# A change to a kernel

A Trainium2 kernel in raw Bass. Each change is traced through the code before it is run; then its result is given, and at the end why.

## The inputs

From the reference program:

~~~python
kernel_name = 'mk_hybrid_d1_jaxref_r4_37da21'
~~~

The reference program's inputs, by name, type and shape:

~~~text
L0_attn_a_x: float32 [2, 2048, 256]
L0_attn_a_Wqkv: float32 [256, 192]
L0_attn_a_Wout: float32 [64, 256]
L0_attn_a_bout: float32 [256]
L0_attn_b_Wq: float32 [256, 256]
L0_attn_b_bq: float32 [256]
L0_attn_b_Wk: float32 [256, 256]
L0_attn_b_bk: float32 [256]
L0_attn_b_Wv: float32 [256, 256]
L0_attn_b_bv: float32 [256]
L0_attn_b_Wo: float32 [256, 256]
L0_attn_b_bo: float32 [256]
L0_ffn_ln_gamma: float32 [256]
L0_ffn_ln_beta: float32 [256]
L0_ffn_abel_w: float32 [256, 256]
L0_ffn_abel_b: float32 [256]
L0_ffn_moe_gate_w: float32 [256, 8]
L0_ffn_moe_gate_b: float32 [8]
L0_ffn_ew1: float32 [8, 256, 512]
L0_ffn_eb1: float32 [8, 512]
L0_ffn_ew2: float32 [8, 512, 256]
L0_ffn_eb2: float32 [8, 256]
L0_ffn_gens: float32 [3, 256, 256]
L0_ffn_gc_w: float32 [512, 1]
L0_ffn_gc_b: float32 [1]
~~~

## The kernel

This version passes the check below. Parts that the changes do not touch are left out, as marked.

~~~python
from collections import namedtuple
from contextlib import ExitStack
import concourse.bass as bass
from concourse import mybir
F32, F32R, BF16, I32 = mybir.dt.float32, mybir.dt.float32r, mybir.dt.bfloat16, mybir.dt.int32
ACT, ALU, AX = mybir.ActivationFunctionType, mybir.AluOpType, mybir.AxisListType
P = 128
EPS = 1e-5
BANK = 512
LOWEST = -3.0e38
Stage = namedtuple("Stage", "sync gpsimd vector scalar tensor norm early_rows turn_rows statistics")
def build(nc, d, out):
    B, N, C = d["L0_attn_a_x"].shape
    HD = d["L0_attn_a_Wout"].shape[0]
    E, _, H = d["L0_ffn_ew1"].shape
    NROT = d["L0_ffn_gens"].shape[0]
    HEADS = 8
    DH = HD // HEADS
    T = B * N
    NT = T // P
    BT = N // P
    KC = C // P
    HC = H // P
    GT = BANK // P
    NG = NT // GT
    SLOTS = 2 * T // P + E - 1
    REGION = T + P
    CW = C + 2
    WORK = 7168
# ... lines 30 to 34 left out
    with ctx:
# ... lines 36 to 38 left out
        def sem(name):
            taken.append(nc.alloc_semaphore(name))
            return taken[-1]
# ... lines 42 to 58 left out
        ew2 = sb("ew2", [P, HC, E, C])
# ... lines 60 to 73 left out
        ident = sb("ident", [P, P])
# ... lines 75 to 91 left out
        work = sb("work", [P, WORK])
        bank = ctx.enter_context(nc.psum_tensor("bank", [P, 8, BANK], F32))
        xg = nc.dram_tensor("slots_in", (E * REGION + P, CW), F32).ap()
        yg = nc.dram_tensor("results", (2 * T + 2 * P * DUMPS, CW), F32).ap()
        low1 = nc.dram_tensor("low1", (E, P, KC * H), F32).ap()
        low2 = nc.dram_tensor("low2", (E, P, HC * C), F32).ap()
# ... lines 98 to 103 stand in the diff
                self.flat, self.at = flat, 0
            def take(self, *shape, dt=F32, rows=P):
                n = 1
                for s in shape:
                    n *= s
                w = n if dt in (F32, I32) else (n + 1) // 2
                v = self.flat[0:rows, self.at:self.at + w]
                self.at += w
                assert self.at <= self.flat.shape[1], self.at
                if dt != F32:
                    v = v.bitcast(dt)
                if len(shape) == 2:
                    v = v.rearrange("p (a b) -> p a b", a=shape[0])
                if len(shape) == 3:
                    v = v.rearrange("p (a b c) -> p a b c", a=shape[0], b=shape[1])
                return v
# ... lines 120 to 123 left out
        wqkv = flat(ab)[:, NT * C - KC * 3 * HD:].rearrange("p (c n) -> p c n", c=KC)
# ... lines 125 to 130 stand in the diff
            return bank[:, b:b + n, :].rearrange("p a b -> p (a b)")
        def copy(eng, o, i, scale=1.0):
            return eng.activation(o, i, ACT.Copy, scale=scale)
        def raised(eng, o, i):
            return eng.activation(o, i, ACT.Copy, bias=1.0)
        def weights():
            a = Arena(flat(xh))
# ... lines 138 to 170 left out
            w_small, w_ew, w_gens, w_proj = sem("w_small"), sem("w_ew"), sem("w_gens"), sem("w_proj")
            zero_ok, zeroed = sem("zero_ok"), sem("blank_tile")
            consts, iotas, order = sem("consts"), sem("iotas"), sem("pool_order")
            drift_ok, ew1_ps, ew1_ok, abw_ps, rows_ok = sem("drift"), sem("ew1_ps"), sem("ew1_centred"), sem("abw_ps"), sem("bias_rows")
            dve = sem("dve_order")
            g_mx, g_row, g_top, g_all, A_ok, AT_ps, AT_ok = sem("g_mx"), sem("g_row"), sem("g_top"), sem("g_all"), sem("A_ok"), sem("AT_ps"), sem("AT_ok")
            horner_ps, X_ok, s_ok = sem("horner_ps"), sem("X_ok"), sem("s_ok")
            A2_ps, A2_ok, A3_ps, A3_ok, A3T_ps, A3T_ok = (sem("A2_ps"), sem("A2_ok"), sem("A3_ps"), sem("A3_ok"),
                                                          sem("A3T_ps"), sem("A3T_ok"))
            poly_ok, b_ok = sem("poly_ok"), sem("b_ok")
            sq_T, ET_ok, sq_Y = sem("sq_T"), sem("ET_ok"), sem("sq_Y")
            rot_T, rot_TS, rot_Y, rot_ok = sem("rot_T"), sem("rot_TS"), sem("rot_Y"), sem("rot_ok")
            eb2_T, eb2_TS, eb2_Y = sem("eb2_T"), sem("eb2_TS"), sem("eb2_Y")
            at_ps, at_ok, vb_ok = sem("at_ps"), sem("at_ok"), sem("vb_ok")
            POLY = 4
# ... lines 186 to 189 left out
            with nc.Block() as block:
                @block.sync
                def _(sp):
# ... lines 193 to 211 left out
                    for q in range(4):
                        ts = slice(q * NT // 4, (q + 1) * NT // 4)
                        sp.dma_start(xs[:, ts, :], d["L0_attn_a_x"].rearrange("b (n p) c -> p (b n) c", p=P)[:, ts, :]
                                     ).then_inc(x_in, 16)
                    sp.dma_start(wqkv, d["L0_attn_a_Wqkv"].rearrange("(c p) n -> p c n", p=P)).then_inc(x_in, 16)
                    sp.dma_start(wout[:], d["L0_attn_a_Wout"]).then_inc(x_in, 16)
                    for b in range(B):
                        sp.dma_start(ctxm[HD:HD + 1, b, :], d["L0_attn_a_bout"].rearrange("(o n) -> o n", o=1)).then_inc(x_in, 16)
# ... lines 220 to 231 left out
                def _(pool):
# ... lines 233 to 246 left out
                    pool.iota(zi, pattern=[[0, 1]], base=2 * T + 2 * P * (DUMPS - 1), channel_multiplier=2).then_inc(iotas, 1)
                    pool.iota(ji, pattern=[[1, SLOTS]], base=0, channel_multiplier=0).then_inc(iotas, 1)
                    then(pool.memset(ident[:], 0.0))
                    select(ident[:], [[-1, P]], 0, 1, ALU.not_equal, 1.0).then_inc(consts, 1)
# ... lines 251 to 400 left out
                def _(pe):
# ... lines 402 to 415 left out
                    pe.transpose(bank[0:1, 7, 0:P], gmx, ident[:]).then_inc(g_row, 1)
# ... lines 417 to 436 left out
                    done = NROT * (POLY - 1)
                    s = pe.value_load(sqi[0:1, 0:1], min_val=1, max_val=24)
                    with pe.Fori(0, s) as i:
                        for m in range(NROT):
                            pe.wait_ge(X_ok, i * NROT + (done + m + 1))
# ... lines 442 to 445 left out
                    pe.wait_ge(X_ok, s * NROT + (done + NROT))
# ... lines 447 to 454 left out
                    pe.wait_ge(w_ew, 16 * (KC + HC))
# ... lines 456 to 489 left out
        def after(eng, semaphore, value):
            if not isinstance(value, int) or value >= 1:
                eng.wait_ge(semaphore, value)
        class Norm:
            def __init__(self, name, arena, ring=2):
# ... lines 495 to 501 left out
                self.stats_ok, self.sums_ok = sem(name + "_stats"), sem(name + "_sums")
                self.var_ok, self.arg_ok, self.root_ok = sem(name + "_var"), sem(name + "_arg"), sem(name + "_root")
            def statistics(self, v, n, tiles):
# ... lines 505 to 510 left out
                v.tensor_tensor(dif, st[:, :, 1], st[:, :, 4], ALU.subtract).then_inc(self.sums_ok, 1)
# ... lines 512 to 519 left out
            def roots(self, pool, n, many=1):
                u = n % self.ring
                at = slice(u * 2 * GT, (u + many) * 2 * GT)
                pool.wait_ge(self.arg_ok, 2 * (n + many))
                pool.tensor_tensor(self.roots_[:, at], self.args[:, at], mhalf[:, 0:1].to_broadcast([P, many * 2 * GT]), ALU.pow).then_inc(self.root_ok, 1)
        class Order:
            def __init__(self, name):
                self.semaphore, self.count = sem(name), 0
            def count_one(self, ins):
                self.count += 1
                ins.then_inc(self.semaphore, 1)
            def settle(self, eng):
                eng.wait_ge(self.semaphore, self.count)
# ... lines 533 to 538 left out
        either = route.take(2 * SLOTS)
# ... lines 540 to 542 left out
        def context():
# ... lines 544 to 552 left out
            nb_ok, ln_ok, lnT_ps, lnT_ok = sem("a_nb"), sem("a_ln"), sem("a_lnT_ps"), sem("a_lnT")
            kvq_ps, vq_ok, kmax_ok, ksh_ok = sem("a_kvq_ps"), sem("a_vq"), sem("a_kmax"), sem("a_kshift")
            kexp_ok, ksum_ok, k_ok, ctx_ps = sem("a_kexp"), sem("a_ksum"), sem("a_k"), sem("a_ctx_ps")
# ... lines 556 to 562 stand in the diff
            rest1 = [fa.take(KC, H) for _ in range(2)]
            rest2 = [fa.take(HH, C) for _ in range(4)]
            high1_ok, rest1_ok, ew1_ok, rest2_ok = sem("high1"), sem("rest1"), sem("ew1"), sem("rest2")
# ... lines 566 to 592 stand in the diff
                    pool.wait_ge(ones_ok, 1)
# ... lines 594 to 596 left out
                def _(v):
                    def rest_first(e):
                        v.wait_ge(high1_ok, KC * (e + 1))
                        after(v, st1[e % 2], 16 * (e // 2))
                        for c in range(KC):
                            v.tensor_tensor(rest1[e % 2][:, c], ew1[:, c, e, :], high1[e % 2][:, c], ALU.subtract).then_inc(rest1_ok, 1)
                    def rest_second(n):
                        e, hs = half(n)
                        v.wait_ge(fold_ok, n + 1)
                        after(v, st2[n % 4], 16 * (n // 4))
                        v.tensor_tensor(rest2[n % 4], bank[:, FY[n % 2], :].rearrange("p (h c) -> p h c", h=HH), ew2[:, hs, e, :],
                                        ALU.subtract).then_inc(rest2_ok, 1)
# ... lines 609 to 619 left out
                    v.wait_ge(x_in, 16 * 8)
# ... lines 621 to 627 stand in the diff
                            h, u = g - 1, (g - 1) % 2
# ... lines 629 to 635 left out
                            v.tensor_tensor(k4, kps, cols(kmax.rearrange("p (t h) -> p t h", t=GT), DH), ALU.subtract
# ... lines 637 to 639 left out
                            v.wait_ge(ksum_ok, 2 * h + 1)
# ... lines 641 to 647 stand in the diff
                        v.tensor_tensor(cm[b], bank[0:HD, 6, b * HD:(b + 1) * HD], hmask[:], ALU.mult).then_inc(cm_ok, 1)
                @block.scalar
                def _(act):
                    def turn(n):
                        act.wait_ge(fold_T, n + 1)
                        after(act, fold_Y, n - 1)
                        copy(act, ew2T[n % 2].rearrange("p c h -> p (c h)"), bank[:, 2, :]).then_inc(fold_TS, 1)
                    def high_first(e, o, signal):
                        for c in range(KC):
                            copy(act, f32r(o[:, c]), ew1[:, c, e, :]).then_inc(signal, 1)
                    def folded(n):
                        e, hs = half(n)
                        act.wait_ge(fold_Y, n + 1)
                        copy(act, f32r(ew2[:, hs, e, :]), bank[:, FY[n % 2], :].rearrange("p (h c) -> p h c", h=HH)).then_inc(fold_ok, 1)
                    for g in range(NG + 1):
                        if g < NG:
                            u = g % 2
# ... lines 665 to 675 stand in the diff
                            after(act, ctx_ps, h - 1)
                            copy(act, qT[0:HD, h * BANK:(h + 1) * BANK], bank[0:HD, 5, :]).then_inc(vq_ok, 1)
                            act.wait_ge(ksh_ok, h + 1)
# ... lines 679 to 686 stand in the diff
                    for b in range(B):
                        act.wait_ge(m_ps, b + 1)
                        copy(act, ctxm[0:HD, b, :], bank[0:HD, b, 0:C], HD ** -0.5).then_inc(m_ok, 1)
# ... lines 690 to 710 stand in the diff
                            pe.wait_ge(ln_ok, GT * (g + 1))
                            after(pe, lnT_ok, g)
                            for c in range(KC):
                                for t in range(GT):
# ... lines 715 to 721 stand in the diff
                            after(pe, ksh_ok, h)
# ... lines 723 to 727 left out
                            for c in range(KC):
                                last = pe.matmul(bank[0:HD, 5, :], wqkv[:, c, 0:HD], lnT[u][:, c, :],
# ... lines 730 to 737 stand in the diff
                            pe.wait_ge(k_ok, h + 1)
                            pe.wait_ge(vq_ok, 2 * (h + 1))
                            for t in range(GT):
                                last = pe.matmul(bank[0:HD, 6, b * HD:(b + 1) * HD], vs[u][:, t, :],
# ... lines 742 to 749 stand in the diff
        def mixture(r):
            at = T if r == 0 else T - 2 * KC * BANK
            xT = Arena(work[:, at:at + 2 * KC * BANK])
            xT = [xT.take(KC, BANK) for _ in range(2)]
            bias = Arena(work[:, at:at + E * C]).take(E, C)
            a = Arena(work[:, (T + 2 * KC * BANK if r == 0 else SMALL):WORK - ROUTE])
# ... lines 756 to 766 left out
            rt = Arena(work[:, 0:T if r == 0 else at])
            prod = rt.take(C, dt=BF16)
            ones, total = rt.take(NT), rt.take(E)
            done = rt.take(E, dt=I32)
            z, gate, shut = ([rt.take(GT) for _ in range(2)] for _ in range(3))
            zz, gw2 = ([rt.take(GT, 2) for _ in range(2)] for _ in range(2))
            BYP = GT - 1
            dg = Arena(work[:, T - 2 * 3 * BYP * P:T])
            assert rt.at <= T - 2 * 3 * BYP * P
            dg = [dg.take(3 * BYP, P) for _ in range(2)]
# ... lines 777 to 782 stand in the diff
            xr = [x.take(CW) for _ in range(RING)]
            xrT = [rows[:, u, :, 0:KC * P] for u in range(2)]
            hid = [x.take(H) for _ in range(2)]
            hidT = [rows[:, u, :, KC * P:] for u in range(2)]
            yr = [x.take(CW) for _ in range(RING)]
            junk = x.take(C)
# ... lines 789 to 799 stand in the diff
            run_ok, d_ok, ed_ok = s("run"), s("d"), s("ed")
            zab_ok = s("zab")
            lg_ps = s("logits_ps")
            tables_ok, padded, scat = s("tables"), s("padded"), s("scattered")
# ... lines 804 to 818 stand in the diff
                dg_ok, mix_ps, last_ok = s("diagonals"), s("mix_ps"), s("last_tile")
# ... lines 820 to 822 left out
            TURNS = (SLOTS - 1 - FIRST) // PASS
            HALF = GT // 2
            assert GT == 4
            TAIL = FIRST + TURNS * PASS
# ... lines 827 to 833 stand in the diff
                with eng.Fori(0, TURNS) as i:
                    run([(i * PASS + k, k % RING, i * ROUNDS + k // RING) for k in range(FIRST, FIRST + PASS)])
                run([(j, j % RING, j // RING) for j in range(TAIL, SLOTS)])
            def is_last(j):
                return isinstance(j, int) and j == SLOTS - 1
            def statistics(v, g):
                if r == 0:
                    for h in range(2):
                        v.wait_ge(att_ps, 2 * g + h + 1)
                        x2 = xs[:, g * GT + 2 * h:g * GT + 2 * h + 2, :].rearrange("p t c -> p (t c)")
                        v.tensor_tensor(x2, x2, bank[:, h, :], ALU.add).then_inc(x1_ok, 1)
                    v.wait_ge(x1_ok, 2 * (g + 1))
# ... lines 846 to 860 left out
            def vector(v):
# ... lines 862 to 871 left out
                def choose(g):
# ... lines 873 to 878 left out
                    v.tensor_scalar(xh[:, tiles(g), C + 1], i1, float(E), None, ALU.add).then_inc(rows_ok, 1)
# ... lines 880 to 882 left out
                    v.tensor_tensor(dtop[:, tiles(g)], m2, m1, ALU.subtract).then_inc(d_ok, 1)
# ... lines 884 to 897 left out
                def dense_gate(g):
                    v.wait_ge(gelu_ok, g + 1)
                    for t in range(g * GT, (g + 1) * GT):
# ... lines 901 to 906 stand in the diff
                if r == 0:
                    statistics(v, 0)
                    statistics(v, 1)
                    v.wait_ge(x_in, STORED)
# ... lines 911 to 915 left out
                for g in range(NG):
# ... lines 917 to 925 left out
                    if g >= 1:
# ... lines 927 to 932 stand in the diff
                v.tensor_copy(tails, ends).then_inc(tables_ok, 1)
# ... lines 934 to 936 left out
                then(v.tensor_tensor_scan(tincl, ones[:, 0:E], ntile, 0.0, ALU.mult, ALU.add))
                sx = cols(sidx[:], E - 1)
                then(v.tensor_tensor(cmpt, sx, tincl[:, 0:E - 1].unsqueeze(1).to_broadcast([P, SLOTS, E - 1]), ALU.is_ge))
                then(v.tensor_reduce(texpf, cmpt, AX.X, ALU.add))
                v.tensor_copy(texp, texpf).then_inc(tables_ok, 1)
                then(v.tensor_tensor(weight, cmpt, ntile[:, 0:E - 1].unsqueeze(1).to_broadcast([P, SLOTS, E - 1]), ALU.mult))
                then(v.tensor_reduce(row, weight, AX.X, ALU.add))
                then(v.tensor_tensor(row, sidx[:], row, ALU.subtract))
                then(v.tensor_scalar(tf, texpf, float(REGION), float(-E * REGION), ALU.mult, ALU.add))
                then(v.scalar_tensor_tensor(row, row, float(P), tf, ALU.mult, ALU.add))
                then(v.tensor_scalar(used, sidx[:], tincl[:, E - 1:E], None, ALU.is_lt))
# ... lines 948 to 964 stand in the diff
                    b = k % RING
                    after(v, y_st[b], 16 * turn)
# ... lines 967 to 992 stand in the diff
                        results_part(j - 1, (k - 1) % RING, turn if k >= 1 else turn - 1)
                        gate_part(j - 1, k - 1)
                    if not is_last(j):
                        route_back(j + 1, k + 1, turn + (k + 1) // RING)
# ... lines 997 to 1046 left out
            def gpsimd(pool):
# ... lines 1048 to 1060 left out
                pool.wait_ge(tables_ok, TROW)
                pool.wait_ge(padded, 16 * E)
                pool.wait_ge(scat, 16 * 2 * NT)
                def fetch(j):
                    at = pool.value_load(trow[0:1, j:j + 1], min_val=0, max_val=E * REGION)
                    pool.dma_start(xr[j % RING], xg[bass.ds(at, P), :]).then_inc(x_ld[j % RING], 16)
                for j in range(RING):
# ... lines 1068 to 1077 stand in the diff
                def spill(g):
                    sp.wait_ge(res_ok, GT * (g + 1))
# ... lines 1080 to 1082 left out
                def fetch_weights(e):
# ... lines 1084 to 1086 left out
                    sp.dma_start(low1_in[:, e].rearrange("p c h -> p (c h)"), low1[e]).then_inc(low_ld, 16)
                    sp.dma_start(low2_in[:, e].rearrange("p h c -> p (h c)"), low2[e]).then_inc(low_ld, 16)
                    if r == 1:
                        sp.dma_start(ew2[:, :, e, :], high2[e].rearrange("p (h c) -> p h c", h=HC)).then_inc(low_ld, 16)
                if r == 0:
# ... lines 1092 to 1114 stand in the diff
                for k in range(RING):
                    sp.wait_ge(y_st[k], 16 * len(range(k, SLOTS, RING)))
# ... lines 1117 to 1119 left out
                y = yg[0:2 * T, :].rearrange("(t p k) c -> p t (k c)", p=P, k=2)
# ... lines 1121 to 1124 left out
                if r == 1:
                    o = out.rearrange("b (n p) c -> p (b n) c", p=P)
                    for g in range(NG):
                        sp.wait_ge(x2_ok, 2 * (g + 1))
                        sp.wait_ge(last_ok, 3 * (g + 1))
# ... lines 1130 to 1135 stand in the diff
                        after(act, ab_ps, g - 1)
                        raised(act, xT[g % 2].rearrange("p c n -> p (c n)"), psum(2, 2)).then_inc(xT_ok, 1)
# ... lines 1138 to 1143 left out
                        copy(act, lg[g % 2], logits).then_inc(lg_ok, 1)
                    if g >= 1:
# ... lines 1146 to 1167 stand in the diff
                for g in range(NG) if r == 1 else ():
# ... lines 1169 to 1185 left out
            def tensor(pe):
                def attend(g):
                    after(pe, x1_ok, 2 * g)
                    for t in range(GT):
                        last = pe.matmul(bank[:, t // 2, (t % 2) * C:(t % 2 + 1) * C],
                                         qT[:, (g * GT + t) * P:(g * GT + t + 1) * P], ctxm[:, g * B // NG, :],
# ... lines 1192 to 1197 stand in the diff
                    return last
                def route(g):
                    pe.wait_ge(xT_ok, g + 1)
                    after(pe, lg_ok, g)
                    for t in range(GT):
                        last = times(logits[:, t, :], g, t, slice(C, C + E))
# ... lines 1204 to 1226 left out
                for g in range(NG + 1):
# ... lines 1228 to 1237 left out
                    if g >= 2:
# ... lines 1239 to 1244 stand in the diff
                pe.wait_ge(xT_ok, NG)
                pe.wait_ge(gelu_ok, NG)
# ... lines 1247 to 1253 stand in the diff
                                         min_val=0, max_val=E - 1)
                def split(o, rows, chunks, high, low, stop):
# ... lines 1256 to 1259 left out
                        last = pe.matmul(o, lo, f32r(high(c)), start=False, stop=(stop and c == chunks[-1]))
# ... lines 1261 to 1287 stand in the diff
                    return split(o, hidT[k % 2], some, lambda c: ew2[:, c, bass.ds(e, 1), :],
                                 lambda c: low2_in[:, bass.ds(e, 1), c, :], some[-1] == HC - 1)
                def down_second(j, k, e):
                    down_part(k, e, range(HC // 2, HC)).then_inc(dn_ps, 1)
# ... lines 1292 to 1328 left out
        def attention(after_it):
# ... lines 1330 to 1351 left out
            y_ld = [sem(f"b_results_loaded{k}") for k in range(3)]
            z_ok, ez_ok, gate_ok, x2_ok = sem("b_z"), sem("b_ez"), sem("b_gate"), sem("b_x2")
            nb_ok, ln_ok, lnT_ps = sem("b_nb"), sem("b_ln"), sem("b_lnT_ps")
            whigh_ok, wlow_ok = sem("b_whigh"), sem("b_wlow")
            khigh_ok, klow_ok, qhigh_ok, vhigh_ok, phigh_ok = (sem("b_khigh"), sem("b_klow"), sem("b_qhigh"), sem("b_vhigh"),
                                                               sem("b_phigh"))
            q_ps, v_ps, q_ok, v_ok = sem("b_q_ps"), sem("b_v_ps"), sem("b_q"), sem("b_v")
            sc_ps, max_ok, exp_ok = sem("b_sc_ps"), sem("b_max"), sem("b_exp")
            pT_ps, pT_ok, pv_ok, inv_ok, x3_ok = sem("b_pT_ps"), sem("b_pT"), sem("b_pv"), sem("b_inv"), sem("b_x3")
# ... lines 1361 to 1363 left out
            at = {x: k for k, x in enumerate(chunks)}
# ... lines 1365 to 1402 left out
            def vector(v):
# ... lines 1404 to 1425 left out
                def gather(g, half):
                    y, a = y_at[place(g)], ab_at[place(g)]
                    some = range(half * GT // 2, (half + 1) * GT // 2)
                    done = 3 * (GT * g + half * GT // 2)
# ... lines 1430 to 1627 left out
            def tensor(pe):
# ... lines 1629 to 1678 left out
                def turn(n, c):
                    k = at[n, c]
                    after(pe, pT_ok, k - 1)
                    for q in range(blocks(n, c)):
                        last = pe.transpose(bank[:, 4 + k % 2, q * P:(q + 1) * P],
                                            prob[n % 2][:, (c * GT + q) * P:(c * GT + q + 1) * P], ident[:])
                    last.then_inc(pT_ps, 1)
# ... lines 1686 to 1696 left out
                def weigh_row(n):
                    turned = n % BT // GT + 1
# ... lines 1699 to 1745 left out
        weights()
# ... lines 1747 to 1752 stand in the diff
            @block.sync
# ... lines 1754 to 1798 left out
~~~

## The check

Each version is built for the chip and then run in the instruction-level simulator with its race detector on. The run must end, and the outputs must be finite and agree with the reference within bounds. A version can fail by a data race, a semaphore race, a deadlock, NaN or inf, wrong values, a read of memory that it has not written, or a refusal by the build. The simulator fills memory that was never written with NaN and refuses most reads of bytes that still belong to an earlier tile. The race detector takes semaphore waits and drains, with what follows from them, as order. Queue order serves between TensorE's matmuls and transposes, except in the row-tile case below; on another engine it does not order a compute instruction's write after an earlier compute instruction's read, whatever the distance. It also counts as data races, when nothing orders them, two engines on one PSUM bank and 32-partition quadrant, reads included; two matmuls from different row tiles of one tiling mode into one bank and quadrant; and two Pool instructions in which different Q7 cores both read or both write the same 16 partitions, the cores being counted from each operand's start partition. A wait on an engine's compute instruction covers its earlier compute instructions. Most reads of SBUF or PSUM bytes last written under another tensor's name are refused, padding included.

## Change 1, to the kernel above

~~~diff
--- before.py
+++ after.py
@@ -98,6 +98,7 @@
         high2 = nc.dram_tensor("high2", (E, P, HC * C), F32).ap()
         xs_out = nc.dram_tensor("residual", (NG, P, GT * C), F32).ap()
         ab_out = nc.dram_tensor("dense", (NG, P, GT * C), F32).ap()
+        turning = nc.dram_tensor("rotation", (P, KC * C), F32).ap()
         x_in = sem("x_in")
         class Arena:
             def __init__(self, flat):
@@ -125,6 +126,23 @@
         R = flat(xh)[:, 0:KC * C].rearrange("p (c j) -> p c j", c=KC)
         def cols(view, bc):
             return view.unsqueeze(len(view.shape)).to_broadcast(list(view.shape) + [bc])
+        HH = HC // 2
+        FOLDS = E
+        def half(n):
+            return n // 2, slice(n % 2 * HH, (n % 2 + 1) * HH)
+        def turn_half(pe, n, b):
+            e, hs = half(n)
+            for c in range(KC):
+                for h in range(HH):
+                    last = pe.transpose(bank[:, b, (c * HH + h) * P:(c * HH + h + 1) * P],
+                                        ew2[:, hs.start + h, e, c * P:(c + 1) * P], ident[:])
+            return last
+        def fold_half(pe, b, turned, rotation):
+            for h in range(HH):
+                for c in range(KC):
+                    last = pe.matmul(bank[:, b, h * C:(h + 1) * C], turned[:, c, h * P:(h + 1) * P], rotation[:, c, :],
+                                     start=(c == 0), stop=(c == KC - 1))
+            return last
         def f32r(view):
             return view.bitcast(F32R)
         def psum(b, n=1):
@@ -556,7 +574,6 @@
             cm_ok, m_ps, ones_ok, m_ok = sem("a_cm"), sem("a_m_ps"), sem("a_ones"), sem("a_m")
             GB = NG // B
             fa = Arena(flat(xh)[:, KC * C:])
-            HH = HC // 2
             ew2T = [fa.take(KC, HH * P) for _ in range(2)]
             fold_T, fold_TS, fold_Y, fold_ok = sem("fold_T"), sem("fold_TS"), sem("fold_Y"), sem("fold_ok")
             high1 = [fa.take(KC, H) for _ in range(2)]
@@ -566,27 +583,25 @@
             st_high = sem("high2_stored")
             st1 = [sem(f"low1_stored{k}") for k in range(2)]
             st2 = [sem(f"low2_stored{k}") for k in range(4)]
-            half = lambda n: (n // 2, slice(n % 2 * HH, (n % 2 + 1) * HH))
             FY = (3, 7)
-            assert 2 * E == 2 * NG
+            assert FOLDS == NG
             with nc.Block() as block:
                 @block.sync
                 def _(sp):
-                    for n in range(2 * E):
-                        e, end = n // 2, n // 2 == E - 1
-                        if n % 2 == 0:
-                            sp.wait_ge(rest1_ok, KC * (e + 1))
-                            sp.dma_start(low1[e], rest1[e % 2].rearrange("p c h -> p (c h)")).then_inc(x_in if end else st1[e % 2], 16)
-                        sp.wait_ge(rest2_ok, n + 1)
-                        sp.dma_start(low2[e][:, n % 2 * HH * C:(n % 2 + 1) * HH * C], rest2[n % 4].rearrange("p h c -> p (h c)")
-                                     ).then_inc(x_in if end else st2[n % 4], 16)
-                        if n % 2:
-                            sp.dma_start(high2[e].rearrange("p (h c) -> p h c", h=HC), ew2[:, :, e, :]).then_inc(x_in if end else st_high, 16)
-                    sp.wait_ge(st_high, 16 * (E - 1))
+                    sp.dma_start(turning, R.rearrange("p c j -> p (c j)")).then_inc(st_high, 16)
+                    for e in range(E):
+                        sp.wait_ge(rest1_ok, KC * (e + 1))
+                        sp.dma_start(low1[e], rest1[e % 2].rearrange("p c h -> p (c h)")).then_inc(x_in if e == E - 1 else st1[e % 2], 16)
+                        sp.wait_ge(rest2_ok, e + 1)
+                        sp.dma_start(low2[e // 2][:, e % 2 * HH * C:(e % 2 + 1) * HH * C], rest2[e % 4].rearrange("p h c -> p (h c)")
+                                     ).then_inc(st2[e % 4], 16)
+                        if e % 2:
+                            sp.dma_start(high2[e // 2].rearrange("p (h c) -> p h c", h=HC), ew2[:, :, e // 2, :]).then_inc(st_high, 16)
+                    sp.wait_ge(st_high, 16 * (1 + FOLDS // 2))
                     for k in range(2):
                         sp.wait_ge(st1[k], 16 * len(range(k, E - 1, 2)))
                     for k in range(4):
-                        sp.wait_ge(st2[k], 16 * len(range(k, 2 * (E - 1), 4)))
+                        sp.wait_ge(st2[k], 16 * FOLDS // 4)
                 @block.gpsimd
                 def _(pool):
                     pool.memset(work[HD:HD + 1, 0:T], 1.0).then_inc(ones_ok, 1)
@@ -621,7 +636,7 @@
                     normalise(0)
                     for g in range(NG + 1):
                         if g >= 1:
-                            rest_second(2 * g - 2)
+                            rest_second(g - 1)
                         if g + 1 < NG:
                             normalise(g + 1)
                         if g >= 1:
@@ -641,7 +656,6 @@
                             v.reciprocal(ksum, ksum).then_inc(ksum_ok, 1)
                             v.wait_ge(ksum_ok, 2 * h + 2)
                             v.tensor_tensor(ks[u], ks[u], cols(ksum, DH), ALU.mult).then_inc(k_ok, 1)
-                            rest_second(2 * g - 1)
                             rest_first(g - 1)
                     v.wait_ge(ctx_ps, NG)
                     for b in range(B):
@@ -665,11 +679,9 @@
                             act.wait_ge(lnT_ps, g + 1)
                             after(act, kvq_ps, g - 1)
                             copy(act, lnT[u].rearrange("p c n -> p (c n)"), psum(0, 2)).then_inc(lnT_ok, 1)
-                            turn(2 * g)
+                            turn(g)
                             after(act, rest1_ok, KC * (g - 1))
                             high_first(g, high1[g % 2], high1_ok)
-                        if g >= 1:
-                            folded(2 * g - 1)
                         if g >= 1:
                             h, u = g - 1, (g - 1) % 2
                             act.wait_ge(kvq_ps, h + 1)
@@ -679,8 +691,7 @@
                             copy(act, vs[u], bank[:, 4, :].rearrange("p (t x) -> p t x", t=GT)[:, :, HD:2 * HD]).then_inc(vq_ok, 1)
                             act.activation(ks[u], ks[u], ACT.Exp).then_inc(kexp_ok, 1)
                         if g < NG:
-                            folded(2 * g)
-                            turn(2 * g + 1)
+                            folded(g)
                         if g >= 1:
                             act.wait_ge(rest1_ok, KC * g)
                             high_first(g - 1, ew1[:, :, g - 1, :], ew1_ok)
@@ -690,21 +701,12 @@
                 @block.tensor
                 def _(pe):
                     def turn(n):
-                        e, hs = half(n)
                         after(pe, fold_TS, n)
-                        for c in range(KC):
-                            for h in range(HH):
-                                last = pe.transpose(bank[:, 2, (c * HH + h) * P:(c * HH + h + 1) * P],
-                                                    ew2[:, hs.start + h, e, c * P:(c + 1) * P], ident[:])
-                        last.then_inc(fold_T, 1)
+                        turn_half(pe, n, 2).then_inc(fold_T, 1)
                     def fold(n):
                         pe.wait_ge(fold_TS, n + 1)
                         after(pe, rest2_ok, n - 1)
-                        for h in range(HH):
-                            for c in range(KC):
-                                last = pe.matmul(bank[:, FY[n % 2], h * C:(h + 1) * C], ew2T[n % 2][:, c, h * P:(h + 1) * P],
-                                                 R[:, c, :], start=(c == 0), stop=(c == KC - 1))
-                        last.then_inc(fold_Y, 1)
+                        fold_half(pe, FY[n % 2], ew2T[n % 2], R).then_inc(fold_Y, 1)
                     for g in range(NG + 2):
                         if g < NG:
                             u = g % 2
@@ -715,7 +717,7 @@
                                     last = pe.transpose(bank[:, c, t * P:(t + 1) * P], ln[u][:, t, c * P:(c + 1) * P],
                                                         ident[:])
                             last.then_inc(lnT_ps, 1)
-                            turn(2 * g)
+                            turn(g)
                         if 1 <= g <= NG:
                             h, u = g - 1, (g - 1) % 2
                             pe.wait_ge(lnT_ok, h + 1)
@@ -730,8 +732,7 @@
                                                  start=(c == 0), stop=(c == KC - 1))
                             last.then_inc(kvq_ps, 1)
                         if g < NG:
-                            fold(2 * g)
-                            turn(2 * g + 1)
+                            fold(g)
                         if g >= 2:
                             h, u = g - 2, (g - 2) % 2
                             b = h // GB
@@ -742,8 +743,6 @@
                                                  ks[u].rearrange("p (t h) e -> p t (h e)", t=GT)[:, t, :],
                                                  start=(h % GB == 0 and t == 0), stop=(h % GB == GB - 1 and t == GT - 1), skip_group_check=True)
                             last.then_inc(ctx_ps, 1)
-                        if g < NG:
-                            fold(2 * g + 1)
                     for b in range(B):
                         pe.wait_ge(cm_ok, b + 1)
                         pe.matmul(bank[0:HD, b, 0:C], cm[b], wout[:], start=True, stop=True).then_inc(m_ps, 1)
@@ -777,6 +776,10 @@
             ntile, tincl, ends = rt.take(E), rt.take(E), rt.take(E)
             cmpn, cmpt, weight = rt.take(E, NT), rt.take(SLOTS, E - 1), rt.take(SLOTS, E - 1)
             tf, row, used = rt.take(SLOTS), rt.take(SLOTS), rt.take(SLOTS)
+            late = Arena(work[:, T - 2304:T])
+            assert rt.at <= T - 2304 or r == 1
+            late_R, late_T = late.take(KC, C), late.take(KC, HH * P)
+            late_rest = [late.take(HH, C) for _ in range(2)]
             RING = 4
             x = Arena(flat(xh))
             x.take(2 * 2 * (KC + HC) * P)
@@ -789,11 +792,15 @@
             back = [x.take(1, dt=I32) for _ in range(RING)]
             spot = [x.take(1) for _ in range(RING)]
             assert RING == DUMPS
+            LATE_FOLDS = 2 * E - FOLDS if r == 0 else 0
             cb = Arena(flat(xh))
             res = [cb.take(GT, 2 * CW).rearrange("p t (k c) -> p t k c", k=2) for _ in range(RING)]
             s = lambda name: sem(f"m{r}_" + name)
             if r == 0:
                 att_ps, x1_ok = s("att_ps"), s("x1")
+                fold_T, fold_TS, fold_Y, fold_ok, rest_ok = s("fold_T"), s("fold_TS"), s("fold_Y"), s("fold"), s("fold_rest")
+                turning_ld, late_high = s("rotation_loaded"), s("late_high_stored")
+                late_st = [s(f"late_low{k}_stored") for k in range(2)]
             nb_ok, xh_ok, res_ok = s("nb"), s("xh"), s("res")
             xT_ps, xT_ok, ab_ps, gelu_ok, lg_ok = s("xT_ps"), s("xT"), s("dense_ps"), s("gelu"), s("logits")
             cnt_ok, rank_ps, pos_ok, slot_ok, rows_ok = (s("cnt"), s("rank_ps"), s("pos"), s("slot"), s("rows"))
@@ -804,15 +811,17 @@
             TAILS, TEXP, TROW, DONE = range(1, 5)
             x_ld = [s(f"x_loaded{k}") for k in range(RING)]
             y_st = [s(f"y_scattered{k}") for k in range(RING)]
-            spot_ok, back_ok, zy_ok = s("spot"), s("back"), s("zy")
-            xrT_ps, xhigh_ok, xrT_ok, up_ps, hid_ok = s("xrT_ps"), s("xhigh"), s("xrT"), s("up_ps"), s("hid")
+            past = r * SLOTS
+            spot_ok, back_ok, zy_ok, y_ok = loop_sems["spot"], loop_sems["back"], loop_sems["zy"], loop_sems["y"]
+            xrT_ps, xhigh_ok, xrT_ok, up_ps, hid_ok = (loop_sems["xrT_ps"], loop_sems["xhigh"], loop_sems["xrT"], loop_sems["up_ps"],
+                                                       loop_sems["hid"])
+            hidT_ps, hhigh_ok, hidT_ok, dn_ps = loop_sems["hidT_ps"], loop_sems["hhigh"], loop_sems["hidT"], loop_sems["down_ps"]
             low_ld = s("weights_loaded")
             bias_ps, bias_ok = s("bias_ps"), s("bias")
             WEIGHTS = 48 if r == 1 else 32
             spilled = [s(f"spilled{k}") for k in range(4)]
             BACK = 32 * NG // 4
             RETURNED = ((xs, xs_out), (ab, ab_out)) if r == 1 else ((xs, xs_out),)
-            hidT_ps, hhigh_ok, hidT_ok, dn_ps, y_ok = s("hidT_ps"), s("hhigh"), s("hidT"), s("down_ps"), s("y")
             if r == 1:
                 y_ld = [(spilled[k], BACK + 32 * NG // 4) for k in range(RING)]
                 z_ok, ez_ok, gate_ok, x2_ok, o_st = s("z"), s("ez"), s("gate"), s("x2"), s("stored")
@@ -827,7 +836,10 @@
             ranks = bank[:, 7, 0:GT * E].rearrange("p (t e) -> p t e", t=GT)
             logits = bank[:, 6 if r == 0 else 1, 0:GT * E].rearrange("p (t e) -> p t e", t=GT)
             tiles = lambda g: slice(g * GT, (g + 1) * GT)
-            STORED = 16 * (8 + 4)
+            STORED = 16 * (8 + 1)
+            def since(eng, semaphore, value):
+                if not isinstance(value, int) or value >= 1:
+                    eng.wait_ge(semaphore, past + value)
             def over_tiles(eng, step=None, run=None):
                 run = run or (lambda tiles: [step(*t) for t in tiles])
                 run([(j, j % RING, j // RING) for j in range(FIRST)])
@@ -901,6 +913,12 @@
                         after(v, zab_ok, t)
                         v.scalar_tensor_tensor(prod, ab[:, t, :], 1.0, gcw[:, 1, :], ALU.mult, ALU.mult,
                                                accum_out=zab[:, t:t + 1]).then_inc(zab_ok, 1)
+                def rest_late(n):
+                    e, hs = half(FOLDS + n)
+                    v.wait_ge(fold_ok, n + 1)
+                    after(v, late_st[n % 2], 16 * (n // 2))
+                    v.tensor_tensor(late_rest[n % 2], bank[:, 1, :].rearrange("p (h c) -> p h c", h=HH), ew2[:, hs, e, :],
+                                    ALU.subtract).then_inc(rest_ok, 1)
                 LATE = {NG // 2: (0,), NG // 2 + 1: (1,), NG // 2 + 2: (2, 3)}
                 assert NG == 8
                 then(v.memset(run[0], 0.0))
@@ -927,6 +945,8 @@
                         locate(g)
                     for h in LATE.get(g, ()):
                         dense_gate(h)
+                    if r == 0 and g == NG - 1:
+                        rest_late(0)
                 v.wait_ge(rank_ps, NG + 1)
                 then(v.tensor_copy(total, bank[:, 6, 0:E]))
                 then(v.tensor_tensor(ends, total, ebase[:], ALU.add))
@@ -948,17 +968,21 @@
                 then(v.tensor_tensor(row, row, used, ALU.mult))
                 then(v.tensor_scalar(row, row, float(E * REGION), None, ALU.add))
                 v.tensor_copy(trow, row).then_inc(tables_ok, 1)
-                v.tensor_scalar(done, tincl, 1.0, None, ALU.max).then_inc(tables_ok, 1)
+                v.tensor_scalar(done, tincl, 1.0, float(past), ALU.max, ALU.add).then_inc(tables_ok, 1)
                 v.wait_ge(ed_ok, 1)
                 then(v.tensor_scalar(wts[:, :, 0], dtop, 1.0, None, ALU.add))
                 then(v.reciprocal(wts[:, :, 0], wts[:, :, 0]))
                 then(v.tensor_tensor(wts[:, :, 1], dtop, wts[:, :, 0], ALU.mult))
                 for g in range(NG // 2, NG):
                     dense_gate(g)
+                    if r == 0:
+                        rest_late(1 + g - NG // 2)
+                for n in range(1 + NG // 2, LATE_FOLDS):
+                    rest_late(n)
                 v.wait_ge(zab_ok, NT)
                 def copy_x(j, k, turn):
-                    v.wait_ge(xhigh_ok, j + 1)
-                    after(v, up_ps, j - 1)
+                    v.wait_ge(xhigh_ok, past + j + 1)
+                    since(v, up_ps, j - 1)
                     q = xrT[k % 2]
                     v.scalar_tensor_tensor(f32r(q[:, 1]), bank[:, k % 2, 0:C], 1.0, q[:, 0], ALU.add, ALU.subtract).then_inc(xrT_ok, 1)
                 def route_back(j, k, turn):
@@ -967,26 +991,26 @@
                     e = texpf[:, j:j + 1] if isinstance(j, int) else texpf[:, bass.ds(j, 1)]
                     v.scalar_tensor_tensor(spot[b], xr[b][:, C + 1:], -2.0 * P * b, xr[b][:, C:C + 1], ALU.max, ALU.add
                                            ).then_inc(spot_ok, 1)
-                    v.wait_ge(spot_ok, j + 1)
+                    v.wait_ge(spot_ok, past + j + 1)
                     v.scalar_tensor_tensor(back[b], xr[b][:, C + 1:], e, spot[b], ALU.not_equal, ALU.add
                                            ).then_inc(back_ok, 1)
                 def results_part(j, k, turn):
                     e = v.value_load(texp[0:1, j:j + 1] if isinstance(j, int) else texp[0:1, bass.ds(j, 1)],
                                      min_val=0, max_val=E - 1)
-                    v.wait_ge(dn_ps, j + 1)
+                    v.wait_ge(dn_ps, past + j + 1)
                     after(v, y_st[k], 16 * turn)
                     v.tensor_tensor(yr[k][:, 0:C], bank[:, 6 + k % 2, 0:C], bias[:, bass.ds(e, 1), :], ALU.add).then_inc(y_ok, 1)
                 def gate_part(j, k):
-                    v.wait_ge(y_ok, j + 1)
-                    after(v, zy_ok, j)
+                    v.wait_ge(y_ok, past + j + 1)
+                    since(v, zy_ok, j)
                     y = yr[k % RING]
                     v.scalar_tensor_tensor(junk, y[:, 0:C], 1.0, gcw[:, 0, :], ALU.mult, ALU.mult,
                                            accum_out=y[:, C:C + 1]).then_inc(zy_ok, 1)
                 def step(j, k, turn):
                     if not is_last(j):
                         copy_x(j + 1, k + 1, turn)
-                    v.wait_ge(hhigh_ok, j + 1)
-                    after(v, dn_ps, j - 1)
+                    v.wait_ge(hhigh_ok, past + j + 1)
+                    since(v, dn_ps, j - 1)
                     q = hidT[k % 2]
                     v.tensor_tensor(f32r(q[:, 1]), bank[:, 4 + k % 2, :], q[:, 0], ALU.subtract).then_inc(hidT_ok, 1)
                     if not isinstance(j, int) or j >= 1:
@@ -1068,10 +1092,10 @@
                     fetch(j)
                 for j in range(SLOTS):
                     if j + RING < SLOTS:
-                        pool.wait_ge(back_ok, j + 1)
+                        pool.wait_ge(back_ok, past + j + 1)
                         fetch(j + RING)
-                    pool.wait_ge(zy_ok, j + 1)
-                    pool.wait_ge(back_ok, j + 1)
+                    pool.wait_ge(zy_ok, past + j + 1)
+                    pool.wait_ge(back_ok, past + j + 1)
                     pool.indirect_dma_start(out=yg, out_offset=bass.IndirectOffsetOnAxis(ap=back[j % RING], axis=0),
                                             in_=yr[j % RING], in_offset=None).then_inc(y_st[j % RING], 16)
             def sync(sp):
@@ -1092,23 +1116,40 @@
                     sp.wait_ge(x_in, STORED)
                 assert E == NG
                 EARLY = 2
+                def store_fold(n):
+                    e, hs = half(FOLDS + n)
+                    sp.wait_ge(rest_ok, n + 1)
+                    sp.dma_start(low2[e][:, hs.start * C:hs.stop * C], late_rest[n % 2].rearrange("p h c -> p (h c)")).then_inc(late_st[n % 2], 16)
+                    if n % 2:
+                        sp.dma_start(high2[e].rearrange("p (h c) -> p h c", h=HC), ew2[:, :, e, :]).then_inc(late_high, 16)
                 for g in range(NG):
+                    if r == 0 and g == NG // 2 + 1:
+                        sp.wait_ge(att_ps, NG)
+                        sp.dma_start(late_R.rearrange("p c j -> p (c j)"), turning).then_inc(turning_ld, 16)
                     spill(g)
                     if 0 <= g - 3 < EARLY:
                         fetch_weights(g - 3)
+                if r == 0:
+                    store_fold(0)
                 sp.wait_ge(tables_ok, TAILS)
                 for e in range(E):
                     at = sp.value_load(tails[0:1, e:e + 1], min_val=e * REGION, max_val=e * REGION + T)
                     sp.dma_start(xg[bass.ds(at, P), :], zero[:]).then_inc(padded, 16)
+                for n in range(1, LATE_FOLDS):
+                    store_fold(n)
                 sp.wait_ge(x_ld[RING - 1], 16)
+                if r == 0:
+                    sp.wait_ge(late_high, 16 * LATE_FOLDS // 2)
+                    for k in range(2):
+                        sp.wait_ge(late_st[k], 16 * LATE_FOLDS // 2)
                 for e in range(EARLY, E):
                     fetch_weights(e)
                 sp.wait_ge(tables_ok, DONE)
                 for g in range(NG):
                     if g < E - 1:
-                        sp.wait_ge(dn_ps, sp.value_load(done[0:1, g:g + 1], min_val=1, max_val=SLOTS))
+                        sp.wait_ge(dn_ps, sp.value_load(done[0:1, g:g + 1], min_val=past + 1, max_val=past + SLOTS))
                     else:
-                        sp.wait_ge(dn_ps, SLOTS)
+                        sp.wait_ge(dn_ps, past + SLOTS)
                     sp.wait_ge(spilled[g % 4], BACK + 16 * len(RETURNED) * (g // 4))
                     for o, i in RETURNED:
                         sp.dma_start(o[:, tiles(g), :].rearrange("p t c -> p (t c)"), i[g]).then_inc(spilled[g % 4], 16)
@@ -1130,6 +1171,14 @@
                         sp.dma_start(o[:, tiles(g), :], xs[:, tiles(g), :]).then_inc(o_st, 16)
                     sp.wait_ge(o_st, 16 * NG)
             def scalar(act):
+                def turned_late(n):
+                    act.wait_ge(fold_T, n + 1)
+                    after(act, fold_Y, n)
+                    copy(act, late_T.rearrange("p c h -> p (c h)"), bank[:, 0, :]).then_inc(fold_TS, 1)
+                def folded_late(n):
+                    e, hs = half(FOLDS + n)
+                    act.wait_ge(fold_Y, n + 1)
+                    copy(act, f32r(ew2[:, hs, e, :]), bank[:, 1, :].rearrange("p (h c) -> p h c", h=HH)).then_inc(fold_ok, 1)
                 for g in range(NG + 1):
                     if g < NG:
                         act.wait_ge(xT_ps, g + 1)
@@ -1146,22 +1195,28 @@
                         act.wait_ge(ab_ps, g)
                         act.activation(ab[:, tiles(g - 1), :].rearrange("p t c -> p (t c)"), psum(4, 2), ACT.Gelu
                                        ).then_inc(gelu_ok, 1)
+                    if r == 0 and g == NG:
+                        turned_late(0)
+                        folded_late(0)
                 act.wait_ge(d_ok, NG)
                 act.activation(dtop, dtop, ACT.Exp).then_inc(ed_ok, 1)
                 act.wait_ge(bias_ps, 1)
                 copy(act, bias.rearrange("p e c -> p (e c)"), psum(2, 4)).then_inc(bias_ok, 1)
+                for n in range(1, LATE_FOLDS):
+                    turned_late(n)
+                    folded_late(n)
                 def high_x(j, k):
-                    act.wait_ge(xrT_ps, j + 1)
-                    after(act, up_ps, j - 1)
+                    act.wait_ge(xrT_ps, past + j + 1)
+                    since(act, up_ps, j - 1)
                     raised(act, f32r(xrT[k % 2][:, 0]), bank[:, k % 2, 0:C]).then_inc(xhigh_ok, 1)
                 def step(j, k, turn):
-                    act.wait_ge(up_ps, j + 1)
-                    after(act, hidT_ps, j - 1)
+                    act.wait_ge(up_ps, past + j + 1)
+                    since(act, hidT_ps, j - 1)
                     act.activation(hid[k % 2], bank[:, 2 + k % 2, :], ACT.Gelu).then_inc(hid_ok, 1)
                     if not is_last(j):
                         high_x(j + 1, k + 1)
-                    act.wait_ge(hidT_ps, j + 1)
-                    after(act, dn_ps, j - 1)
+                    act.wait_ge(hidT_ps, past + j + 1)
+                    since(act, dn_ps, j - 1)
                     copy(act, f32r(hidT[k % 2][:, 0]), bank[:, 4 + k % 2, :]).then_inc(hhigh_ok, 1)
                 high_x(0, 0)
                 over_tiles(act, step)
@@ -1192,6 +1247,13 @@
                                          start=True, stop=True)
                         if t % HALF == HALF - 1:
                             last.then_inc(att_ps, 1)
+                def turn_late(n):
+                    after(pe, fold_TS, n)
+                    turn_half(pe, FOLDS + n, 0).then_inc(fold_T, 1)
+                def fold_late(n):
+                    pe.wait_ge(fold_TS, n + 1)
+                    after(pe, rest_ok, n)
+                    fold_half(pe, 1, late_T, late_R).then_inc(fold_Y, 1)
                 def times(o, g, t, some):
                     for c in range(KC):
                         last = pe.matmul(o, xT[g % 2][:, c, t * P:(t + 1) * P], abw[:, c, some], start=(c == 0), stop=(c == KC - 1))
@@ -1239,6 +1301,12 @@
                         rank(g - 1)
                     if g == 1:
                         dense(0)
+                if r == 0:
+                    pe.wait_ge(x1_ok, 2 * NG)
+                    pe.wait_ge(turning_ld, 16)
+                    turn_late(0)
+                    fold_late(0)
+                    turn_late(1)
                 pe.wait_ge(run_ok, NG)
                 pe.wait_ge(lg_ok, NG)
                 pe.matmul(bank[:, 6, 0:E], onesb[:], run[NG % 2], start=True, stop=True).then_inc(rank_ps, 1)
@@ -1247,7 +1315,13 @@
                 for e in range(E):
                     last = pe.matmul(bank[:, 2 + e // 2, e % 2 * C:(e % 2 + 1) * C], sel[:, e, :], eb2p[:], start=True, stop=True)
                 last.then_inc(bias_ps, 1)
+                for n in range(1, LATE_FOLDS):
+                    fold_late(n)
+                    if n + 1 < LATE_FOLDS:
+                        turn_late(n + 1)
                 pe.wait_ge(bias_ok, 1)
+                if r == 0:
+                    pe.wait_ge(fold_ok, LATE_FOLDS)
                 pe.wait_ge(tables_ok, TEXP)
                 def expert(j):
                     return pe.value_load(texp[0:1, j:j + 1] if isinstance(j, int) else texp[0:1, bass.ds(j, 1)],
@@ -1261,27 +1335,27 @@
                     return last
                 def turn_x(j, k, turn):
                     pe.wait_ge(x_ld[k % RING], turn * 16 + 16)
-                    after(pe, xrT_ok, j - 1)
+                    since(pe, xrT_ok, j - 1)
                     for c in range(KC):
                         last = pe.transpose(bank[:, k % 2, c * P:(c + 1) * P], xr[k % RING][:, c * P:(c + 1) * P], ident[:])
                     last.then_inc(xrT_ps, 1)
                 def up(j, k, e, load):
                     pe.wait_ge(low_ld, e * WEIGHTS + WEIGHTS)
-                    pe.wait_ge(xrT_ok, j + 1)
-                    after(pe, hid_ok, j - 1)
+                    pe.wait_ge(xrT_ok, past + j + 1)
+                    since(pe, hid_ok, j - 1)
                     o = bank[:, 2 + k % 2, :]
                     split(o, xrT[k % 2], range(KC), lambda c: ew1[:, c, bass.ds(e, 1), :], lambda c: low1_in[:, bass.ds(e, 1), c, :], True
                           ).then_inc(up_ps, 1)
                     return [expert(t) for t in load]
                 def turn_h(j, k):
-                    pe.wait_ge(hid_ok, j + 1)
-                    after(pe, hidT_ok, j - 1)
+                    pe.wait_ge(hid_ok, past + j + 1)
+                    since(pe, hidT_ok, j - 1)
                     for c in range(HC):
                         last = pe.transpose(bank[:, 4 + k % 2, c * P:(c + 1) * P], hid[k % 2][:, c * P:(c + 1) * P], ident[:])
                     last.then_inc(hidT_ps, 1)
                 def down_first(j, k, e):
-                    pe.wait_ge(hidT_ok, j + 1)
-                    after(pe, y_ok, j - 1)
+                    pe.wait_ge(hidT_ok, past + j + 1)
+                    since(pe, y_ok, j - 1)
                     down_part(k, e, range(HC // 2))
                 def down_part(k, e, some):
                     o = bank[:, 6 + k % 2, 0:C]
@@ -1747,6 +1821,8 @@
         context()
         release(1)
         order = Order("v_order")
+        loop_sems = {x: sem("loop_" + x) for x in ("spot", "back", "zy", "y", "xrT_ps", "xhigh", "xrT", "up_ps", "hid", "hidT_ps", "hhigh",
+                                                   "hidT", "down_ps")}
         first, last = mixture(0), mixture(1)
         middle = attention(last)
         with nc.Block() as block:
~~~

### Trace

1. Hunks in order.
 - DRAM `turning` is new. `HH`, `half`, `turn_half`, `fold_half` are hoisted, with `FOLDS = E`.
 - `context()` runs 8 folds instead of 16: `st2`, `st_high`, `x_in`, banks 2 and `FY`, on sync, vector, scalar and tensor.
 - `mixture`: `late` arena over `work[:, T-2304:T]`, `LATE_FOLDS`, new r=0 semaphores, 14 loop semaphores shared through `loop_sems` with offset `past`, `STORED = 16*9`.
 - Late folds are added on vector, sync, scalar and tensor, using banks 0 and 1, `late_R`, `late_T`, `late_rest`.
 - `done` gains `+past`; loop waits gain `past` or become `since`.

2. Sizes. `assert NG == 8` and `E == NG` give T=4096, NT=32, SLOTS=64+7=71. `xT` is copied from two banks, so KC=2 and C=256; `hidT` fills one bank, so HC=4, H=512, HH=2. Context folds n=0..7, experts 0..3; late folds use `half(FOLDS + n)`, 8..15, experts 4..7. Every half is folded once.

3. Context counts.
 - `x_in`: four xs, wqkv, wout, two ctxm = 8, plus `low1[7]` = 9, equal to `STORED`. That store follows `rest1_ok`, which vector raises after its own `x_in, 16*8` wait, so it cannot meet that wait.
 - `st_high`: `turning` plus e=1,3,5,7 is 5, matching `1 + FOLDS // 2`.
 - `st2[k]`: two stores each, 32 = `16 * FOLDS // 4`.
 - `st1`: four and three, as `range(k, E-1, 2)` says.

4. Context order. Does one fold per group break a buffer handoff? PE `turn(g)` waits `fold_TS` g for bank 2. Act writes `ew2T[n%2]` after `fold_Y` n-1, so fold n-2 is done. `fold(n)` waits `rest2_ok` n-1, so the last reader of `FY[n%2]` is done, and that reader waited for act's `fold_ok`. Vector's `rest_second(g-1)` at iteration g needs `folded(g-1)`, which act issues in iteration g-1. At g=4+1, `rest_second(4)` needs `st2[0]>=16`, store 0, which needs only `rest_first(0)` and `rest_second(0)`. No cycle. The high store at e odd waits `rest2_ok` e+1, covering both halves.

5. `late` space. It takes 512+512+2·512=2048 of 2304. Does `rt` reach it? 128+32+8+8+24+32+24+256+497+497+213=1719, below 1792. The assertion holds and nothing in `rt` overlaps.

6. `late_R` covers columns 1792..2303, where `qT` is live: group 3 reads 1536..2047, group 4 reads 2048..2559. `sp.wait_ge(att_ps, NG)` is 8, two per group, so groups 0..3 only. Is group 4 still open? The load sits at g=5, after `spill(4)` waited `res_ok` 20. The fifth group's results rest on its residual, which `statistics` adds only after `att_ps` 10. The instruction raising `res_ok` is left out, but it must follow that normalisation. The wait looks short, yet group 4 is carried by `spill(4)`. `turning` itself was stored before `st_high` was passed in context.

7. `late_T` (2304..2815) is written by act after `fold_T`; PE's transposes come after `pe.wait_ge(x1_ok, 2 * NG)`, so every attend has ended. `late_rest` follows `fold_ok`. Both come after the `qT` reads.

8. Banks 0 and 1 at the start: attends wrote them and vector's adds read them; `x1_ok` 16 closes that. Bias uses banks 2..5, total bank 6, ranks 7: no overlap.

9. Late trip n=0: PE `turn_late(0)`, act `turned_late(0)` raises `fold_TS` 1, PE folds to bank 1, act `folded_late(0)`, vector `rest_late(0)` at g=7. Can vector block PE before this? The preceding `locate(g)` suggests rank 7 is already issued; its wait is left out. Act reaches it after logits and Gelu of group 7, both from PE's earlier loop.
 n=1: `turn_late(1)` waits `fold_TS` 1 and is issued before bias; act takes it after `bias_ok`. `fold_late(1)` waits `rest_ok` 1, vector's read of bank 1.
 Middle n=3: vector needs `late_st[1]>=16`, `store_fold(1)`, which sync issues after padding; padding needs only `TAILS`, already raised. Act writes `late_T` after `fold_Y` 3.
 n=7: vector's g=4..7 gives 1..4, the tail loop 5..7. `late_high` gets four stores, 64; each `late_st` four, 64. Both match.

10. Before the expert loop PE waits `fold_ok` 8, so all `ew2` is written and bank 0's reader is done. Vector's `rest_late(7)` may still be reading bank 1, since nothing makes PE wait for `rest_ok` 8. `turn_x(1)` writes bank 1, and `since(pe, xrT_ok, 0)` waits for nothing. If `up(0)` precedes it, `xrT_ok` 1 comes from `copy_x(0)`, issued on vector after `rest_late(7)`, and a wait on an engine's compute instruction covers its earlier compute instructions. The order of `turn_x(1)` and `up(0)` is left out. Act's step, Gelu of j and then `high_x(j + 1)`, fits `up(j)` before `turn_x(j+1)`, without proving it. This remains the weak place.

11. Weights: sync fetches experts 0 and 1 early, whose low parts were stored in context; experts 2..7 follow the `late_st` waits. r=1 reads `high2` after `late_high`.

12. Shared loop semaphores: each has one incrementing engine in both mixtures. With r=1, past=71; the first wait on `xrT_ps` is 72, beyond the 71 of mixture 0. Integer values below 1 skip, as fresh semaphores would. `done` becomes max(tincl,1)+71, within `max_val=past+SLOTS`. Pool and sync waits on `back_ok`, `zy_ok`, `dn_ps` are shifted. Fourteen names replace 28 while nine are added, so the total falls. An unshifted wait in omitted lines cannot be excluded, but none is printed.

13. Operands: `rest_late` has one PSUM input and an SBUF output; act writes fp32-width words; the stores are plain copies on the SP queue. `fold_half` finishes h=0 before h=1 starts in the bank, so the cleared bits the Trainium skill's PSUM page describes harm nothing.

14. Weighing: no certain fault is found. The riskiest access is `turn_x(1)` on bank 1 against `rest_late(7)`, closed by `pe.wait_ge(xrT_ok, past + j + 1)` in `up(0)` if that comes first; otherwise a data race. Next is the `late_R` load, closed by `sp.wait_ge(res_ok, GT * (g + 1))`. The forecast is a pass.

Verdict before the run: it passes the check (chance of passing: 69 in 100).

### Result

The version passed the check. It also gave the right result on a Trainium2 chip.

## Why change 1 passed

A near version failed with a semaphore race:

~~~text
SemaphoreRace: DVE (I-6261) waits for semaphore $128 m0_folds_stored >= 16, which can be met by SP (I-1677) (incremented it to 16) and also by SP (I-1793) (incremented it to 48): on hardware the wait may pass after either.
~~~

From that version to this one:

~~~diff
--- before.py
+++ after.py
@@ -800,5 +800,6 @@
                 att_ps, x1_ok = s("att_ps"), s("x1")
                 fold_T, fold_TS, fold_Y, fold_ok, rest_ok = s("fold_T"), s("fold_TS"), s("fold_Y"), s("fold"), s("fold_rest")
-                turning_ld, late_st = s("rotation_loaded"), s("folds_stored")
+                turning_ld, late_high = s("rotation_loaded"), s("late_high_stored")
+                late_st = [s(f"late_low{k}_stored") for k in range(2)]
             nb_ok, xh_ok, res_ok = s("nb"), s("xh"), s("res")
             xT_ps, xT_ok, ab_ps, gelu_ok, lg_ok = s("xT_ps"), s("xT"), s("dense_ps"), s("gelu"), s("logits")
@@ -916,5 +917,5 @@
                     e, hs = half(FOLDS + n)
                     v.wait_ge(fold_ok, n + 1)
-                    after(v, late_st, 16 * (n - 1) + 16 * ((n - 1) // 2))
+                    after(v, late_st[n % 2], 16 * (n // 2))
                     v.tensor_tensor(late_rest[n % 2], bank[:, 1, :].rearrange("p (h c) -> p h c", h=HH), ew2[:, hs, e, :],
                                     ALU.subtract).then_inc(rest_ok, 1)
@@ -1119,7 +1120,7 @@
                     e, hs = half(FOLDS + n)
                     sp.wait_ge(rest_ok, n + 1)
-                    sp.dma_start(low2[e][:, hs.start * C:hs.stop * C], late_rest[n % 2].rearrange("p h c -> p (h c)")).then_inc(late_st, 16)
+                    sp.dma_start(low2[e][:, hs.start * C:hs.stop * C], late_rest[n % 2].rearrange("p h c -> p (h c)")).then_inc(late_st[n % 2], 16)
                     if n % 2:
-                        sp.dma_start(high2[e].rearrange("p (h c) -> p h c", h=HC), ew2[:, :, e, :]).then_inc(late_st, 16)
+                        sp.dma_start(high2[e].rearrange("p (h c) -> p h c", h=HC), ew2[:, :, e, :]).then_inc(late_high, 16)
                 for g in range(NG):
                     if r == 0 and g == NG // 2 + 1:
@@ -1139,5 +1140,7 @@
                 sp.wait_ge(x_ld[RING - 1], 16)
                 if r == 0:
-                    sp.wait_ge(late_st, 16 * (LATE_FOLDS + LATE_FOLDS // 2))
+                    sp.wait_ge(late_high, 16 * LATE_FOLDS // 2)
+                    for k in range(2):
+                        sp.wait_ge(late_st[k], 16 * LATE_FOLDS // 2)
                 for e in range(EARLY, E):
                     fetch_weights(e)
~~~

The change most easily breaks at the handoff of `late_rest[n % 2]`. Sync may have store 0, store 1 and the `high2` store in flight together, because store 1 waits only for `rest_ok` 2 and `rest_late(1)` waits for no store.

The near version counted them all on one `late_st`. `rest_late(2)` waited for 16, meaning store 0. The message says that I-1677 (to 16) and I-1793 (to 48) can both meet that wait; likely they are store 0 and the first `high2` store. On the chip, partial increments of later DMAs could let vector overwrite a buffer still being read (not run). The Trainium skill's DMA page gives the rule: one semaphore per in-flight slot.

Here `late_st[n % 2], 16 * (n // 2)` holds. Store n+2 needs `rest_ok` n+3, raised by `rest_late(n + 2)`, which first waits for store n, so each `late_st[k]` has one store in flight. The four `high2` stores may overlap on `late_high`, but its only wait is for their full total, 64.

The trace in hindsight. Step 9 decided it, but only in part: it counted `late_st[1]>=16` and the totals 64 correctly, yet did not ask whether two stores in flight share a semaphore, the near version's fault.

Steps 1 and 12 are false: "14 loop semaphores" and "Fourteen names replace 28". The `loop_sems` list has 13 names, replacing 26; with nine added, the total still falls, by 4.

Step 10 rested on the left-out order of `turn_x(1)` and `up(0)`; the pass settles that the detector finds no race on bank 1. Step 6's left-out `res_ok` increment and step 9's unseen wait in `locate(g)` likewise gave no reported fault, and step 12's doubt about an unshifted wait brought no failure.

To carry over. When a change adds DMA stores from a double-buffered tile, check for each intermediate wait whether another store can be in flight on the same semaphore; use one semaphore per slot, and share one only where each wait is for the full total, or where every increment that a wait does not count is ordered after that wait or after the increments it counts.
